# First layer norm from raw bn_stats fields, and B/C bf16 split moved partly from GpSimd to ScalarE

A Trainium2 kernel in raw Bass, reviewed for correctness before it was run.

## The reference

~~~python
import numpy as np
import jax
import jax.numpy as jnp
def _softmax(x, axis=-1):
    return jax.nn.softmax(x, axis=axis)
def _gelu(x):
    return jax.nn.gelu(x, approximate=True)
def _silu(x):
    return jax.nn.silu(x)
def _sigmoid(x):
    return jax.nn.sigmoid(x)
def _layernorm(x, axis=-1, eps=1e-05):
    m = jnp.mean(x, axis=axis, keepdims=True)
    v = jnp.var(x, axis=axis, keepdims=True)
    return (x - m) / jnp.sqrt(v + eps)
def _scatter_add(tgt, idx, src, axis=0):
    return tgt.at[idx].add(src)
def _segment_sum(src, seg, n):
    return jax.ops.segment_sum(src, seg, n)
kernel_name = 'mk_early_fusion_d1_tok_img768_r4_d892bf'
def setup_inputs(seed: int=0):
    np.random.seed(seed)
    _w = jnp.asarray
    def _rec_inputs():
        import jax
        import jax.numpy as jnp
        _rk = jax.random.key(seed)
        x = -0.000147625 + 0.999875 * jax.random.normal(jax.random.fold_in(_rk, 1), (32, 3, 224, 224), jnp.float32)
        txt = 0.000690276 + 0.553291 * jax.random.normal(jax.random.fold_in(_rk, 2), (32, 77, 192), jnp.float32)
        return (x, txt)
    x, txt = _rec_inputs()
    def _L0_tok_setup():
        import jax, jax.numpy as jnp
        import numpy as np
        PATCH = 16
        key = jax.random.key(seed)
        ks = jax.random.split(key, 5)
        B, C, H, W = (64, 3, 224, 224)
        D = 192
        NP = H // PATCH * (W // PATCH)
        return {'x': jax.random.normal(ks[0], (B, C, H, W), jnp.float32), 'conv_w': jax.random.normal(ks[1], (D, C, PATCH, PATCH), jnp.float32) * 0.02, 'conv_b': jax.random.normal(ks[2], (D,), jnp.float32) * 0.02, 'cls_token': jax.random.normal(ks[3], (1, 1, D), jnp.float32) * 0.02, 'pos_emb': jax.random.normal(ks[4], (1, NP + 1, D), jnp.float32) * 0.02}
    _L0_tok_all = _L0_tok_setup()
    _L0_tok_in = {k: v for k, v in _L0_tok_all.items() if k in ('conv_w', 'conv_b', 'cls_token', 'pos_emb')}
    del _L0_tok_all
    def _L0_attn_setup():
        import jax, jax.numpy as jnp
        import numpy as np
        D_MODEL, D_STATE, D_INNER, DT_RANK, D_CONV, K = (192, 16, 384, 48, 3, 2)
        B_SZ, L_SEQ = (2, 512)
        def _selective_scan(u, delta, A, Bp, Cp, Dk):
            def step(h, inp):
                d_t, u_t, b_t, c_t = inp
                dA = jnp.exp(d_t[..., None] * A)
                h = h * dA + (d_t * u_t)[..., None] * b_t[:, None, :]
                y_t = jnp.einsum('bdn,bn->bd', h, c_t)
                return (h, y_t)
            h0 = jnp.zeros((u.shape[0], u.shape[2], A.shape[1]), dtype=u.dtype)
            xs = (jnp.swapaxes(delta, 0, 1), jnp.swapaxes(u, 0, 1), jnp.swapaxes(Bp, 0, 1), jnp.swapaxes(Cp, 0, 1))
            _, ys = jax.lax.scan(step, h0, xs)
            return jnp.swapaxes(ys, 0, 1) + u * Dk
        def _direction(u_k, xw_k, dtw_k, dtb_k, Alog_k, D_k):
            x_dbl = jnp.einsum('bld,rd->blr', u_k, xw_k)
            dt_in, Bp, Cp = jnp.split(x_dbl, [DT_RANK, DT_RANK + D_STATE], axis=-1)
            delta = jax.nn.softplus(jnp.einsum('blr,dr->bld', dt_in, dtw_k) + dtb_k)
            A = -jnp.exp(Alog_k)
            return _selective_scan(u_k, delta, A, Bp, Cp, D_k)
        key = jax.random.key(seed)
        ks = jax.random.split(key, 10)
        s = lambda k, shp, sc=0.02: jax.random.normal(k, shp, dtype=jnp.float32) * sc
        return {'x': jax.random.normal(ks[0], (B_SZ, L_SEQ, D_MODEL), dtype=jnp.float32), 'in_proj_w': s(ks[1], (2 * D_INNER, D_MODEL)), 'conv_w': s(ks[2], (D_INNER, 1, D_CONV), 0.3), 'conv_b': s(ks[3], (D_INNER,), 0.1), 'x_proj_w': s(ks[4], (K, DT_RANK + 2 * D_STATE, D_INNER)), 'dt_proj_w': s(ks[5], (K, D_INNER, DT_RANK), 0.1), 'dt_proj_b': s(ks[6], (K, D_INNER), 0.1), 'A_logs': s(ks[7], (K * D_INNER, D_STATE), 0.5), 'Ds': jnp.ones((K * D_INNER,), dtype=jnp.float32), 'out_proj_w': s(ks[8], (D_MODEL, D_INNER))}
    _L0_attn_all = _L0_attn_setup()
    _L0_attn_in = {k: v for k, v in _L0_attn_all.items() if k in ('in_proj_w', 'conv_w', 'conv_b', 'x_proj_w', 'dt_proj_w', 'dt_proj_b', 'A_logs', 'Ds', 'out_proj_w')}
    del _L0_attn_all
    def _L0_ffn_setup():
        import jax, jax.numpy as jnp
        import numpy as np
        S, B, DIM = (256, 4, 192)
        N_EXPERTS = 8
        HID = 512
        key = jax.random.key(seed)
        ks = jax.random.split(key, 6)
        scale = 0.02
        return {'hidden_states': jax.random.normal(ks[0], (S, B, DIM), dtype=jnp.float32), 'router_w': jax.random.normal(ks[1], (DIM, N_EXPERTS), dtype=jnp.float32) * scale, 'router_b': jnp.zeros((N_EXPERTS,), dtype=jnp.float32), 'w1': jax.random.normal(ks[2], (N_EXPERTS, DIM, HID), dtype=jnp.float32) * scale, 'w2': jax.random.normal(ks[3], (N_EXPERTS, DIM, HID), dtype=jnp.float32) * scale, 'w3': jax.random.normal(ks[4], (N_EXPERTS, HID, DIM), dtype=jnp.float32) * scale}
    _L0_ffn_all = _L0_ffn_setup()
    _L0_ffn_in = {k: v for k, v in _L0_ffn_all.items() if k in ('router_w', 'router_b', 'w1', 'w2', 'w3')}
    del _L0_ffn_all
    return {'x': x, 'txt': txt, 'L0_tok_conv_w': _L0_tok_in['conv_w'], 'L0_tok_conv_b': _L0_tok_in['conv_b'], 'L0_tok_cls_token': _L0_tok_in['cls_token'], 'L0_tok_pos_emb': _L0_tok_in['pos_emb'], 'L0_attn_in_proj_w': _L0_attn_in['in_proj_w'], 'L0_attn_conv_w': _L0_attn_in['conv_w'], 'L0_attn_conv_b': _L0_attn_in['conv_b'], 'L0_attn_x_proj_w': _L0_attn_in['x_proj_w'], 'L0_attn_dt_proj_w': _L0_attn_in['dt_proj_w'], 'L0_attn_dt_proj_b': _L0_attn_in['dt_proj_b'], 'L0_attn_A_logs': _L0_attn_in['A_logs'], 'L0_attn_Ds': _L0_attn_in['Ds'], 'L0_attn_out_proj_w': _L0_attn_in['out_proj_w'], 'L0_ffn_router_w': _L0_ffn_in['router_w'], 'L0_ffn_router_b': _L0_ffn_in['router_b'], 'L0_ffn_w1': _L0_ffn_in['w1'], 'L0_ffn_w2': _L0_ffn_in['w2'], 'L0_ffn_w3': _L0_ffn_in['w3']}
def reference(x, txt, L0_tok_conv_w, L0_tok_conv_b, L0_tok_cls_token, L0_tok_pos_emb, L0_attn_in_proj_w, L0_attn_conv_w, L0_attn_conv_b, L0_attn_x_proj_w, L0_attn_dt_proj_w, L0_attn_dt_proj_b, L0_attn_A_logs, L0_attn_Ds, L0_attn_out_proj_w, L0_ffn_router_w, L0_ffn_router_b, L0_ffn_w1, L0_ffn_w2, L0_ffn_w3):
    import jax
    import jax.numpy as jnp
    def _L0_tok_ref(x, conv_w, conv_b, cls_token, pos_emb):
        import jax, jax.numpy as jnp
        import numpy as np
        PATCH = 16
        B, C, H, W = x.shape
        D = conv_w.shape[0]
        nh, nw = (H // PATCH, W // PATCH)
        patches = x.reshape(B, C, nh, PATCH, nw, PATCH).transpose(0, 2, 4, 1, 3, 5)
        patches = patches.reshape(B, nh * nw, C * PATCH * PATCH)
        w = conv_w.reshape(D, C * PATCH * PATCH)
        tokens = jnp.einsum('bnk,dk->bnd', patches, w) + conv_b
        cls = jnp.broadcast_to(cls_token, (B, 1, D))
        out = jnp.concatenate([cls, tokens], axis=1)
        return out + pos_emb
    def _L0_attn_ref(x, in_proj_w, conv_w, conv_b, x_proj_w, dt_proj_w, dt_proj_b, A_logs, Ds, out_proj_w):
        import jax, jax.numpy as jnp
        import numpy as np
        D_MODEL, D_STATE, D_INNER, DT_RANK, D_CONV, K = (192, 16, 384, 48, 3, 2)
        B_SZ, L_SEQ = (2, 512)
        def _selective_scan(u, delta, A, Bp, Cp, Dk):
            def step(h, inp):
                d_t, u_t, b_t, c_t = inp
                dA = jnp.exp(d_t[..., None] * A)
                h = h * dA + (d_t * u_t)[..., None] * b_t[:, None, :]
                y_t = jnp.einsum('bdn,bn->bd', h, c_t)
                return (h, y_t)
            h0 = jnp.zeros((u.shape[0], u.shape[2], A.shape[1]), dtype=u.dtype)
            xs = (jnp.swapaxes(delta, 0, 1), jnp.swapaxes(u, 0, 1), jnp.swapaxes(Bp, 0, 1), jnp.swapaxes(Cp, 0, 1))
            _, ys = jax.lax.scan(step, h0, xs)
            return jnp.swapaxes(ys, 0, 1) + u * Dk
        def _direction(u_k, xw_k, dtw_k, dtb_k, Alog_k, D_k):
            x_dbl = jnp.einsum('bld,rd->blr', u_k, xw_k)
            dt_in, Bp, Cp = jnp.split(x_dbl, [DT_RANK, DT_RANK + D_STATE], axis=-1)
            delta = jax.nn.softplus(jnp.einsum('blr,dr->bld', dt_in, dtw_k) + dtb_k)
            A = -jnp.exp(Alog_k)
            return _selective_scan(u_k, delta, A, Bp, Cp, D_k)
        xz = x @ in_proj_w.T
        x_conv, z = jnp.split(xz, 2, axis=-1)
        xc = jnp.swapaxes(x_conv, 1, 2)
        pad = (D_CONV - 1) // 2
        xc = jax.lax.conv_general_dilated(xc, conv_w, window_strides=(1,), padding=[(pad, pad)], feature_group_count=D_INNER, dimension_numbers=('NCH', 'OIH', 'NCH'))
        xc = xc + conv_b[None, :, None]
        u = jnp.swapaxes(jax.nn.silu(xc), 1, 2)
        u_dirs = jnp.stack([u, jnp.flip(u, axis=1)])
        A_logs_k = A_logs.reshape(K, D_INNER, D_STATE)
        Ds_k = Ds.reshape(K, D_INNER)
        y_dirs = jax.vmap(_direction)(u_dirs, x_proj_w, dt_proj_w, dt_proj_b, A_logs_k, Ds_k)
        y_scanned = y_dirs[0] + jnp.flip(y_dirs[1], axis=1)
        y_gated = y_scanned * z
        return y_gated @ out_proj_w.T
    def _L0_ffn_ref(hidden_states, router_w, router_b, w1, w2, w3):
        import jax, jax.numpy as jnp
        import numpy as np
        S, B, DIM = (256, 4, 192)
        N_EXPERTS = 8
        HID = 512
        s, b, h = hidden_states.shape
        route = jax.nn.softmax(hidden_states @ router_w + router_b, axis=2)
        max_prob = jnp.max(route, axis=2).reshape(-1, 1)
        max_ind = jnp.argmax(route, axis=2).reshape(-1)
        x = hidden_states.reshape(-1, h)
        out = jnp.zeros_like(x)
        for e in range(N_EXPERTS):
            mask = (max_ind == e)[:, None]
            xe = jnp.where(mask, x, 0.0)
            oe = jax.nn.silu(xe @ w1[e]) * (xe @ w2[e]) @ w3[e]
            out = out + jnp.where(mask, oe, 0.0)
        out = out.astype(jnp.bfloat16) * max_prob
        return out.reshape(s, b, h)
    h = _L0_tok_ref(x, L0_tok_conv_w, L0_tok_conv_b, L0_tok_cls_token, L0_tok_pos_emb)
    h = jnp.concatenate([h, txt], axis=1)
    h = h + _L0_attn_ref(_layernorm(h, axis=-1), L0_attn_in_proj_w, L0_attn_conv_w, L0_attn_conv_b, L0_attn_x_proj_w, L0_attn_dt_proj_w, L0_attn_dt_proj_b, L0_attn_A_logs, L0_attn_Ds, L0_attn_out_proj_w)
    h = h + _L0_ffn_ref(_layernorm(h, axis=-1), L0_ffn_router_w, L0_ffn_router_b, L0_ffn_w1, L0_ffn_w2, L0_ffn_w3)
    return h
_drawn_inputs = setup_inputs
def setup_inputs(seed=0):
    import zlib
    import numpy as np
    out = dict(_drawn_inputs(seed))
    spreads = {'L0_attn_Ds': (1.0, 0.6), 'L0_ffn_router_b': (0.0, 0.8)}
    factors = {'L0_tok_cls_token': 8.0,
     'L0_attn_conv_b': 3.088,
     'L0_attn_x_proj_w': 8.0,
     'L0_attn_dt_proj_w': 8.0,
     'L0_attn_dt_proj_b': 8.0,
     'L0_attn_A_logs': 8.0,
     'L0_ffn_router_w': 8.0,
     'L0_ffn_w1': 8.0,
     'L0_ffn_w2': 8.0,
     'L0_ffn_w3': 8.0}
    for name, (base, spread) in spreads.items():
        noise = np.random.default_rng([zlib.crc32(name.encode()), seed]).standard_normal(out[name].shape)
        drawn = base * np.exp(spread * noise) if base else spread * noise
        out[name] = jnp.asarray(drawn.astype(out[name].dtype))
    for name, factor in factors.items():
        out[name] = (out[name] * factor).astype(out[name].dtype)
    return out
~~~

## The kernel before

This version passed the check below.

Parts that the change does not touch are left out, as marked.

~~~python
import concourse.bass as bass
from concourse import mybir
from contextlib import ExitStack
def early_fusion_kernel(nc: bass.Bass, patches, txt, convT, conv_bias, cls, pos, inT, dw_w, dw_b, xpT, dtT, dt_b,
                        a_logs, d_skip, outT, router_w, router_b, w1, w2, w3, out):
    f32, bf16, u32, i32 = mybir.dt.float32, mybir.dt.bfloat16, mybir.dt.uint32, mybir.dt.int32
    ALU, ACT, AX = mybir.AluOpType, mybir.ActivationFunctionType, mybir.AxisListType
    B = patches.shape[0]
    KC = patches.shape[2]
    NPOS = patches.shape[3]
    NTXT = txt.shape[1]
    D = txt.shape[2]
    DH = D // 2
    L = NPOS + NTXT
    J = outT.shape[1]
    NS = a_logs.shape[2]
    RANK = (dtT.shape[0] - 64) if dtT.shape[0] > 64 else dtT.shape[0]
    E = router_w.shape[2]
    HID = w1.shape[3]
    HC = HID // 128
    T = B * L
    EPS = 1e-5
    ROWS = [(NPOS + 1) // 2, NPOS // 2, NTXT]
    OFF = [0, ROWS[0], NPOS]
    R0 = ROWS[0]
    NT = (T + 127) // 128
    NX = (NT * 128 - E) // 128 + E
    hn_d = nc.dram_tensor("ln1_T", (B, DH, 2 * L), f32, kind="Internal").ap()
    h0_d = nc.dram_tensor("h0", (B, R0, 3 * D), f32, kind="Internal").ap()
    h1_d = nc.dram_tensor("h1", (NT * 128, D), f32, kind="Internal").ap()
    sorted_x = nc.dram_tensor("sorted_x", (NX * 128, D), f32, kind="Internal").ap()
    sorted_y = nc.dram_tensor("sorted_y", (NX * 128, D), bf16, kind="Internal").ap()
    top = ExitStack()
    with top:
        def sem(name):
            return top.enter_context(nc.semaphore(name))
        def sb(stack, name, shape, dt=f32):
            return stack.enter_context(nc.sbuf_tensor(name, shape, dt))
        def ps(stack, name, shape):
            return stack.enter_context(nc.psum_tensor(name, shape, f32))
        ident = sb(top, "ident", [128, 128])
        zero_s = sb(top, "zero_s", [128, D])
        s1 = ExitStack()
        convT_s = sb(s1, "convT_s", [128, KC, D])
        posb = sb(s1, "posb", [R0, 2, D])
        emb_bias = sb(s1, "emb_bias", [R0, 2, D])
        xt = [sb(s1, f"xt{p}", [128, KC, NPOS]) for p in range(2)]
        h0 = [sb(s1, f"h0_{p}", [R0, 3, D]) for p in range(2)]
        xn = [sb(s1, f"xn{p}", [R0, 3, D]) for p in range(2)]
        hnT = [sb(s1, f"hnT{p}", [DH, 2, L]) for p in range(2)]
        bst = [sb(s1, f"bst{p}", [R0, 3, 6]) for p in range(2)]
        mv = [sb(s1, f"mv{p}", [R0, 3, 2]) for p in range(2)]
        sd = [sb(s1, f"sd{p}", [R0, 3, 3]) for p in range(2)]
        ps1 = ExitStack()
        emb_ps = ps(ps1, "emb_ps", [128, 2, 2, 512])
        tr_ps = ps(ps1, "tr_ps", [128, 2, 2, 512])
        s1.close()
        ps1.close()
        HN = NS // 2
        PAIRS = HN // 2
        RING = 6
        s2 = ExitStack()
        inT_s = sb(s2, "inT_s", [DH, 2, 2 * J * 128])
        xpT_s = sb(s2, "xpT_s", [128, J, xpT.shape[2]])
        dtT_s = sb(s2, "dtT_s", [dtT.shape[0], J * 128])
        outT_s = sb(s2, "outT_s", [128, J, D])
        dww = sb(s2, "dww", [128, J, 3])
        dwb = sb(s2, "dwb", [128, J])
        dtb = sb(s2, "dtb", [128, 2 * J])
        alog = sb(s2, "alog", [128, 2 * J, NS])
        a_neg = sb(s2, "a_neg", [128, 2 * J, NS])
# ... lines 72 to 75 left out
        hx = [sb(s2, f"hx{p}", [DH, 2, L]) for p in range(2)]
        hres = [sb(s2, f"hres{p}", [R0, 3, D]) for p in range(2)]
        xc = sb(s2, "xc", [128, J, L])
        u_s = sb(s2, "u_s", [128, J, L])
        z_s = [sb(s2, f"z_s{p}", [128, J, L]) for p in range(2)]
        dt_in = sb(s2, "dt_in", [dtT.shape[0], L])
        bcf = sb(s2, "bcf", [96, 2, L])
        rest1 = sb(s2, "rest1", [96, L])
        mid = sb(s2, "mid", [96, L], bf16)
        bcs = [sb(s2, f"bcs{p}", [96, 2, L], bf16) for p in range(2)]
        absx = sb(s2, "absx", [128, J, L])
        relx = sb(s2, "relx", [128, J, L])
# ... lines 88 to 95 left out
        y_ps = ps(ps2, "y_ps", [128, J, 512])
        misc = ps(ps2, "misc", [128, 512])
        s2.close()
        ps2.close()
# ... lines 100 to 144 left out
        TB = 512 // E
        NB = (NT + TB - 1) // TB
# ... lines 147 to 158 left out
        h0_ok = sem("h0_ok")
        st_chain = sem("st_chain")
        sqrt_ok = sem("sqrt_ok")
        xn_ok = sem("xn_ok")
        tr_ok = sem("tr_ok")
        hnT_ok = sem("hnT_ok")
        hn_out = [sem(f"hn_out{p}") for p in range(2)]
        h0_out = [sem(f"h0_out{p}") for p in range(2)]
        set2 = sem("set2")
        pads = sem("pads")
        hx_in = [sem(f"hx_in{p}") for p in range(2)]
        hres_in = [sem(f"hres_in{p}") for p in range(2)]
        misc_full = sem("misc_full")
        misc_free = sem("misc_free")
        xc_mid = sem("xc_mid")
        xc_left = sem("xc_left")
        u_ok = sem("u_ok")
        sp_exp = sem("sp_exp")
        sp_ln = sem("sp_ln")
        split = sem("split")
        delta_ok = sem("delta_ok")
        du_ok = sem("du_ok")
        bc_full = sem("bc_full")
        dbu = sem("dbu")
        da_ok = sem("da_ok")
        scan_ok = sem("scan_ok")
        hc_full = sem("hc_full")
        hc_free = sem("hc_free")
        skip_ok = sem("skip_ok")
        gated = sem("gated")
        h1_out = [sem(f"h1_out{p}") for p in range(2)]
        zero_ok = sem("zero_ok")
        zero_out = sem("zero_out")
        h1_in = sem("h1_in")
        ln2 = sem("ln2")
        sqrt2 = sem("sqrt2")
        xn2_ok = sem("xn2_ok")
        tr2_ok = sem("tr2_ok")
# ... lines 197 to 218 left out
        PADDED = NT * 128 > T
        GROUP = 8
# ... lines 221 to 223 left out
        ROUTE_LT = NB + 3
        ROUTE_HOT = NB + 5
        ROUTE_ALL = ROUTE_HOT + 2 + 2 * NB + 1 + E + 3 + 2 + 5 + E + 1
        block = top.enter_context(nc.Block())
        USES = [(0, 2, "o", 0, 0), (0, 3, "o", 1, 0), (0, 4, "o", 2, 0),
# ... lines 229 to 233 left out
        NO = 3
        NF = len(USES) - NO
        def use_count(i, n):
            if isinstance(i, int) and i == B:
                return use_count(B - 1, NO) + n
            return n - NO if i is None else NF + len(USES) * i - NO + n
        LAST_USES = use_count(B - 1, NO)
        def uses_at(i, unit, step):
            found = []
            for n, (a, b, kind, j, k) in enumerate(USES):
                if (a, b) == (unit, step) and not (is_first(i) if kind == "o" else is_last(i)):
                    found.append((n, kind, j, k))
            return found
        def is_first(i):
            return isinstance(i, int) and i == 0
        def is_last(i):
# ... lines 250 to 274 left out
        def _(sp):
            def load_xt(i, p):
                sp.dma_start(xt[p][:, :, :], patches[i]).then_inc(xt_in[p], 16)
            def load_txt(i, p):
                sp.dma_start(h0[p][0:NTXT, 2, :], txt[i]).then_inc(txt_in[p], 16)
            sp.dma_start(convT_s[:, :, :], convT).then_inc(w1_in, 16)
            load_xt(0, 0)
            sp.dma_start(posb[:, 0, :], pos[0:R0]).then_inc(w1_in, 16)
            sp.dma_start(posb[0:ROWS[1], 1, :], pos[R0:NPOS]).then_inc(w1_in, 16)
            sp.dma_start(emb_bias[1:R0, 0, :], conv_bias[0:R0 - 1]).then_inc(w1_in, 16)
            sp.dma_start(emb_bias[0:1, 0, :], cls).then_inc(w1_in, 16)
            sp.dma_start(emb_bias[0:ROWS[1], 1, :], conv_bias[0:ROWS[1]]).then_inc(w1_in, 16)
# ... lines 287 to 290 left out
            def store1(i, p, g):
                sp.wait_ge(xn_ok, i + 1)
                sp.dma_start(h0_d[i], h0[p][:, :, :].rearrange("r t d -> r (t d)")).then_inc(h0_out[p], 16)
                sp.wait_ge(hnT_ok, i + 1)
                sp.dma_start(hn_d[i], hnT[p][:, :, :].rearrange("r t d -> r (t d)")).then_inc(hn_out[p], 16)
# ... lines 296 to 321 left out
            def store_h1(i, p, count):
                sp.wait_ge(misc_free, count)
                for t in range(3):
                    sp.dma_start(h1_d[bass.ds(L * i + OFF[t], ROWS[t])], hres[p][0:ROWS[t], t, :])\
                      .then_inc(h1_out[p], 16)
            def body(i, p, g):
                if not is_last(i):
                    if not is_first(i):
                        sp.wait_ge(misc_full, use_count(i - 1, 8) + 1)
                    load_hx(i + 1, 1 - p)
                if not (isinstance(i, int) and i < 2):
                    sp.wait_ge(h1_out[p], 48 * g)
                load_res(i, p)
                if not is_first(i):
                    store_h1(i - 1, 1 - p, use_count(i, NO))
            load_hx(0, 0)
# ... lines 338 to 344 left out
            for p in range(2):
                sp.wait_ge(h1_out[p], 48 * (B // 2))
            sp.wait_ge(misc_free, LAST_USES + NO)
            sp.wait_ge(zero_out, 32 if PADDED else 16)
            sp.dma_start(xn2[:, :, :], h1_d.rearrange("(t p) d -> p t d", p=128)).then_inc(h1_in, 16)
            for dst, src in ((rw_s, router_w), (rb_s, router_b), (w1_s, w1), (w2_s, w2), (w3_s, w3)):
                d = dst[tuple(slice(None) for _ in dst.shape)]
                sp.dma_start(d, src).then_inc(w3_in, 16)
            def load_xs(t, p):
# ... lines 354 to 378 left out
        def _(gp):
            gp.memset(zero_s[:, :], 0.0).then_inc(zero_ok, 1)
            gp.memset(ident[:, :], 0.0).then_inc(gp_set, 1)
            gp.wait_ge(gp_set, 1)
            gp.affine_select(out=ident[:, :], in_=ident[:, :], compare_op=ALU.not_equal, fill=1.0, base=0,
                             pattern=[[-1, 128]], channel_multiplier=1).then_inc(gp_set, 1)
            gp.wait_ge(hnT_ok, B)
            gp.wait_ge(xn_ok, B)
            for p in range(2):
                gp.wait_ge(hn_out[p], 16 * (B // 2))
                gp.wait_ge(h0_out[p], 16 * (B // 2))
            gp.memset(sel[:, :, :], 0.0).then_inc(gp_set, 1)
            for part in range(3):
                gp.wait_ge(gp_set, 3 + part)
                gp.affine_select(out=sel[:, :, :], in_=sel[:, :, :], compare_op=ALU.not_equal, fill=1.0,
                                 base=-32 * part, pattern=[[-1, 2 * NS], [0, 128]], channel_multiplier=1)\
                  .then_inc(gp_set, 1)
            for buf in (dA[0], dA[1], h_s):
                gp.memset(buf[:, :, :, 0:1], 0.0).then_inc(pads, 1)
            def split_bc(i, k, p):
                base = 5 * (2 * i + k)
                gp.wait_ge(misc_free, use_count(None if is_first(i) else i - 1, 10 + k) + 1)
                if not (isinstance(i, int) and i < 2):
                    gp.wait_ge(bc_full, 8 * 4 * (i - 1))
                gp.tensor_copy(bcs[p][:, k, :], bcf[:, k, :]).then_inc(split, 1)
                gp.wait_ge(split, base + 1)
                gp.tensor_tensor(rest1[:, :], bcf[:, k, :], bcs[p][:, k, :], ALU.subtract).then_inc(split, 1)
                gp.wait_ge(split, base + 2)
                gp.tensor_copy(mid[:, :], rest1[:, :]).then_inc(split, 1)
                gp.wait_ge(split, base + 3)
                gp.tensor_copy(bcs[p][32:64, k, :], mid[32:64, :]).then_inc(split, 1)
                gp.tensor_tensor(bcs[p][64:96, k, :], rest1[64:96, :], mid[64:96, :], ALU.subtract)\
                  .then_inc(split, 1)
                gp.wait_ge(split, base + 5)
            def delta_du(i, k, p):
                gp.wait_ge(sp_ln, 2 * i + k + 1)
                if not is_first(i):
                    gp.wait_ge(da_ok, 3 * (4 * (i - 1) + 2 * k + 2))
                gp.tensor_tensor(delta[:, k, :, :], relx[:, :, :], absx[:, :, :], ALU.add).then_inc(delta_ok, 1)
                gp.wait_ge(delta_ok, 2 * i + k + 1)
                gp.wait_ge(u_ok, i + 1)
                if not (isinstance(i, int) and i < 2):
                    gp.wait_ge(dbu, 3 * PAIRS * 4 * (i - 1))
                gp.tensor_tensor(du[p][:, k, :, :], delta[:, k, :, :], u_s[:, :, :], ALU.mult).then_inc(du_ok, 1)
            def body(i, p):
                for k in range(2):
                    split_bc(i, k, p)
                for k in range(2):
                    delta_du(i, k, p)
            body(0, 0)
            body(1, 1)
            if B > 2:
# ... lines 431 to 435 left out
            gp.wait_ge(gp_set, 7)
            gp.affine_select(out=tri[:, :], in_=ones[:, :], compare_op=ALU.is_gt, fill=0.0, base=0,
                             pattern=[[1, 128]], channel_multiplier=-1).then_inc(gp_set, 1)
            gp.iota(start_f[:, :], pattern=[[128, NX]], base=0, channel_multiplier=0,
                    allow_small_or_imprecise_dtypes=True).then_inc(gp_set, 1)
            gp.iota(prio[:, :], pattern=[[-1, E]], base=E, channel_multiplier=0,
                    allow_small_or_imprecise_dtypes=True).then_inc(gp_set, 1)
            gp.wait_ge(route, ROUTE_ALL)
            for t in range(NT):
                gp.indirect_dma_start(sorted_x, bass.IndirectOffsetOnAxis(ap=slot_u[:, t:t + 1], axis=0),
                                      xn2[:, t, :], None).then_inc(scat, 16)
            def store_ys(t, p):
                gp.wait_ge(ys_ok, t + 1)
                gp.dma_start(sorted_y[bass.ds(128 * t, 128)], ys[p][:, :]).then_inc(ys_out[p], 16)
            in_pairs(gp, NX, store_ys)
            for p in range(2):
                gp.wait_ge(ys_out[p], 16 * ((NX + 1 - p) // 2))
            for t in range(NT):
                gp.indirect_dma_start(yr[:, t, :], None, sorted_y,
                                      bass.IndirectOffsetOnAxis(ap=slot_u[:, t:t + 1], axis=0)).then_inc(yr_in, 16)
        @block.scalar
        def _(act):
            def ln1(i, p, g):
                act.wait_ge(st_chain, 8 * i + 7)
                act.activation(sd[p][:, :, 1], sd[p][:, :, 0], ACT.Sqrt).then_inc(sqrt_ok, 1)
                act.wait_ge(tr_ok, i + 1)
                act.wait_ge(hn_out[p], 16 * g)
                act.activation(hnT[p][:, :, :], tr_ps[0:DH, p, :, 0:L], ACT.Copy).then_inc(hnT_ok, 1)
            with act.Fori(0, B // 2) as g:
                for p in range(2):
                    ln1(2 * g + p, p, g)
            act.wait_ge(w2_in, 16 * W2_DMAS)
            act.activation(a_neg[:, :, :], alog[:, :, :], ACT.Exp).then_inc(set2, 1)
            act.wait_ge(set2, 3)
            def take(i, n, kind, j, k, p):
                count = use_count(i, n)
                nxt = 0 if i is None else i + 1
                act.wait_ge(misc_full, count + 1)
                if kind == "x":
                    if i is not None:
                        act.wait_ge(u_ok, nxt)
                    act.activation(xc[:, j, :], misc[:, 0:L], ACT.Identity, bias=dwb[:, j:j + 1],
                                   scale=dww[:, j, 1:2]).then_inc(xc_mid, 1)
                elif kind == "z":
                    if j == 0 and i is not None and not is_first(i):
                        act.wait_ge(gated, 3 * i)
                    act.activation(z_s[p][:, j, :], misc[:, 0:L], ACT.Copy).then_inc(misc_free, 1)
                    if j == 2:
                        silu(nxt, i)
                elif kind == "dt":
                    act.activation(dt_in[:, :], misc[0:dtT.shape[0], 0:L], ACT.Copy).then_inc(misc_free, 1)
                elif kind == "bc":
                    if i is not None:
                        act.wait_ge(split, 5 * (2 * (nxt - 1) + k + 1))
                    act.activation(bcf[:, k, :], misc[0:96, 0:L], ACT.Copy).then_inc(misc_free, 1)
                elif kind == "p":
                    if j == 0 and not (i is None and k == 0):
                        act.wait_ge(delta_ok, 2 * nxt + k)
                    b = dtb[:, J * k + j:J * k + j + 1]
                    act.activation(absx[:, j, :], misc[:, 0:L], ACT.Abs, bias=b).then_inc(sp_exp, 1)
                    act.activation(relx[:, j, :], misc[:, 0:L], ACT.Relu, bias=b).then_inc(misc_free, 1)
                    if j == 2:
                        c = 4 * (2 * nxt + k)
                        act.wait_ge(sp_exp, c + 3)
                        act.activation(absx[:, :, :], absx[:, :, :], ACT.Exp, scale=-1.0).then_inc(sp_exp, 1)
                        act.wait_ge(sp_exp, c + 4)
                        act.wait_ge(misc_free, count + 1)
                        act.activation(absx[:, :, :], absx[:, :, :], ACT.Ln, bias=1.0).then_inc(sp_ln, 1)
            def silu(nxt, i):
                act.wait_ge(misc_free, use_count(i, 5) + 1)
                if i is not None:
                    act.wait_ge(skip_ok, nxt)
                    act.wait_ge(du_ok, 2 * nxt)
                act.activation(u_s[:, :, :], xc[:, :, :], ACT.Silu).then_inc(u_ok, 1)
            def exps(i, unit, items):
                k, half = unit // 2, unit % 2
                v = unit % 2
                V = 4 * i + unit
                for m in items:
                    j, n = m // HN, m % HN
                    if n == 0:
                        act.wait_ge(delta_ok, 2 * i + k + 1)
                        if not (isinstance(V, int) and V < 2):
                            act.wait_ge(scan_ok, 3 * (V - 2) + j + 1)
                    a = a_neg[:, J * k + j, half * HN + n:half * HN + n + 1]
# ... lines 521 to 534 left out
            for n, kind, j, k in front_uses():
                take(None, n, kind, j, k, 0)
            act.wait_ge(pads, 3)
            exps(0, 0, range(J * HN))
# ... lines 539 to 544 left out
            act.wait_ge(ln2, LN2_VAR)
            act.activation(root[:, :], stat[:, 4, :], ACT.Sqrt).then_inc(sqrt2, 1)
            def x2T_copy(t, p):
                act.wait_ge(tr2_ok, t + 1)
                if not (isinstance(t, int) and t < 2):
                    act.wait_ge(lg_ok, t - 1)
                act.activation(x2T[p][:, :, :], tr3[0:DH, p, 0:256].rearrange("p (a b) -> p a b", a=2),
                               ACT.Copy).then_inc(x2T_ok, 1)
            in_pairs(act, NT, x2T_copy)
            act.wait_ge(route, ROUTE_LT)
            act.activation(lt[:, :, :], lt[:, :, :], ACT.Exp).then_inc(rexp, 1)
            def xsT_copy(t, p):
                act.wait_ge(xsT_ps, t + 1)
                if not (isinstance(t, int) and t < 2):
                    act.wait_ge(up_ok, t - 1)
                act.activation(xsT[p][:, :, :], tr3[0:DH, p, 0:256].rearrange("p (a b) -> p a b", a=2),
                               ACT.Copy).then_inc(xsT_ok, 1)
            def expert(t, p, g):
                if t_in(t):
# ... lines 564 to 569 left out
                if t_in(t - 1):
                    act.wait_ge(actT_ps, t)
                    if not (isinstance(t, int) and t < 3):
                        act.wait_ge(dn_ok, t - 2)
                    act.activation(actT[1 - p][:, :, :], at_ps[:, :].rearrange("p (a b) -> p a b", a=HC), ACT.Copy)\
                       .then_inc(actT_ok, 1)
            xsT_copy(0, 0)
# ... lines 577 to 579 left out
        def _(pe):
            def embed(i, p, g):
                pe.wait_ge(xt_in[p], 16 * g + 16)
                pe.wait_ge(h0_ok, i - 1 if not (isinstance(i, int) and i < 2) else 0)
                for t in range(2):
                    for c in range(KC):
# ... lines 586 to 588 left out
            def transpose1(i, p):
                pe.wait_ge(xn_ok, i + 1)
                pe.wait_ge(hnT_ok, i - 1 if not (isinstance(i, int) and i < 2) else 0)
                for t in range(3):
                    for h in range(2):
                        mm = pe.transpose(tr_ps[0:DH, p, h, OFF[t]:OFF[t] + ROWS[t]],
                                          xn[p][0:ROWS[t], t, DH * h:DH * h + DH], ident[0:ROWS[t], 0:ROWS[t]])
                mm.then_inc(tr_ok, 1)
            pe.wait_ge(w1_in, 16 * W1_DMAS)
# ... lines 598 to 608 left out
            def put(i, n, kind, j, k, p, g):
                count = use_count(i, n)
                nxt = 0 if i is None else i + 1
                if not (isinstance(count, int) and count == 0):
                    pe.wait_ge(misc_free, count)
                if kind == "x" or kind == "z":
                    if kind == "x" and j == 0:
                        pe.wait_ge(hx_in[p], 16 * g + 16)
                    c0 = 128 * j + (J * 128 if kind == "z" else 0)
                    for h in range(2):
                        mm = pe.matmul(misc[:, 0:L], inT_s[:, h, c0:c0 + 128], hx[p][:, h, :],
                                       start=(h == 0), stop=(h == 1))
                elif kind == "dt" or kind == "bc":
                    if kind == "dt":
                        pe.wait_ge(u_ok, nxt + 1)
                        c0, m = 192, dtT.shape[0]
                    else:
                        c0, m = 96 * k, 96
                    for jj in range(J):
                        mm = pe.matmul(misc[0:m, 0:L], xpT_s[:, jj, c0:c0 + m], u_s[:, jj, :],
                                       start=(jj == 0), stop=(jj == J - 1))
                elif kind == "p":
                    r = slice(64 * k, 64 * k + RANK)
                    mm = pe.matmul(misc[:, 0:L], dtT_s[r, 128 * j:128 * j + 128], dt_in[r, :], start=True, stop=True)
                elif kind == "o":
                    pe.wait_ge(gated, 3 * i)
                    for jj in range(J):
                        mm = pe.matmul(misc[0:ROWS[j], 0:D], yg[:, jj, OFF[j]:OFF[j] + ROWS[j]], outT_s[:, jj, :],
                                       start=(jj == 0), stop=(jj == J - 1))
                mm.then_inc(misc_full, 1)
            def broadcast(i, unit, step, p):
                U = 4 * i + unit
                k, half = unit // 2, unit % 2
                if unit % 2 == 0 and step == 0:
                    pe.wait_ge(split, 5 * (2 * i + k + 1))
                if step >= 6:
                    pe.wait_ge(hc_full, 12 * U + 3 * (step - 6) + 3)
                elif step >= 2:
                    pe.wait_ge(dbu, 12 * U + 3 * (step - 2) + 3)
                elif not (isinstance(U, int) and U == 0):
                    pe.wait_ge(hc_full, 12 * (U - 1) + 3 * (step + 2) + 3)
                for m in range(2):
                    n = (0 if step < 4 else NS) + half * HN + 2 * (step % 4) + m
                    mm = pe.matmul(bc_ps[:, step % 2, m, 0:L], sel[:, n, :], bcs[p][:, k, :], start=True, stop=True)
                mm.then_inc(bc_full, 1)
            def accumulate(i, unit, q):
                U = 4 * i + unit
                last = unit == 3 and q == PAIRS - 1
                for j in range(J):
                    pe.wait_ge(hc_full, 12 * U + 3 * q + j + 1)
                    for m in range(2):
                        mm = pe.matmul(y_ps[:, j, 0:L], ident[:, :], hc[:, (3 * q + j) % RING, m, :],
                                       start=False, stop=last and m == 1)
                    mm.then_inc(hc_free, 1)
            def skip(i):
                if not is_first(i):
                    pe.wait_ge(gated, 3 * i)
                for j in range(J):
                    mm = pe.matmul(y_ps[:, j, 0:L], diag_d[:, j, :], u_s[:, j, :], start=True, stop=False)
                mm.then_inc(skip_ok, 1)
            def body(i, p, g):
                for unit in range(4):
                    for step in range(8):
# ... lines 672 to 676 left out
                        elif step == 0 and unit > 0:
                            accumulate(i, unit - 1, PAIRS - 1)
                        elif step == 0 and not is_first(i):
                            accumulate(i - 1, 3, PAIRS - 1)
                        for n, kind, j, k in uses_at(i, unit, step):
# ... lines 682 to 686 left out
            for n, kind, j, k in front_uses():
                put(None, n, kind, j, k, 0, 0)
            body(0, 0, 0)
            if B > 2:
# ... lines 691 to 698 left out
            def tile2(t, p):
                if t_of(t, NT):
                    pe.wait_ge(xn2_ok, t + 1)
                    if not (isinstance(t, int) and t < 2):
                        pe.wait_ge(x2T_ok, t - 1)
                    for h in range(2):
# ... lines 705 to 728 left out
            def transpose_x(t, p, g):
                pe.wait_ge(xs_in[p], 16 * g + 16)
                if not (isinstance(t, int) and t < 2):
                    pe.wait_ge(xsT_ok, t - 1)
                for h in range(2):
                    mm = pe.transpose(tr3[0:DH, p, 128 * h:128 * h + 128], xs[p][:, DH * h:DH * h + DH], ident[:, :])
                mm.then_inc(xsT_ps, 1)
            def expert(t, p, g):
                if t_in(t):
                    e = expert_of(t)
                    pe.wait_ge(xsT_ok, t + 1)
                    if not (isinstance(t, int) and t < 2):
                        pe.wait_ge(act_ok, t - 1)
                    for n, w in enumerate((w1_s, w2_s)):
# ... lines 743 to 749 left out
                if t_in(t - 1):
                    pe.wait_ge(act_ok, t)
                    if not (isinstance(t, int) and t < 2):
                        pe.wait_ge(actT_ok, t - 1)
                    for c in range(HC):
# ... lines 755 to 757 left out
                if t_in(t - 2):
                    e = expert_of(t - 2)
                    pe.wait_ge(actT_ok, t - 1)
                    if not (isinstance(t, int) and t < 3):
                        pe.wait_ge(ys_ok, t - 2)
                    for c in range(HC):
# ... lines 764 to 771 left out
        def _(dve):
            for n, b in enumerate((h0[0], h0[1], xn[0], xn[1])):
                dve.memset(b[:, :, :], 0.0).then_inc(clear1, 1)
            dve.wait_ge(w1_in, 16 * W1_DMAS)
            for t in range(2):
                dve.tensor_tensor(posb[0:ROWS[t], t, :], posb[0:ROWS[t], t, :], emb_bias[0:ROWS[t], t, :], ALU.add)\
                   .then_inc(posb_ok, 1)
            dve.wait_ge(posb_ok, 2)
            dve.wait_ge(clear1, 4)
            def embed(i, p, g):
                dve.wait_ge(emb_mm, i + 1)
                dve.wait_ge(h0_out[p], 16 * g)
                for t in range(2):
                    a = dve.tensor_tensor(h0[p][0:ROWS[t], t, :], emb_ps[0:ROWS[t], p, t, 0:D],
                                          posb[0:ROWS[t], t, :], ALU.add)
                a.then_inc(h0_ok, 1)
                dve.wait_ge(h0_ok, i + 1)
                dve.wait_ge(txt_in[p], 16 * g + 16)
                for t in range(3):
                    dve.bn_stats(bst[p][:, t, :], h0[p][:, t, :]).then_inc(st_chain, 1)
                for t in range(3):
                    dve.wait_ge(st_chain, 8 * i + t + 1)
                    dve.bn_aggr(mv[p][:, t, :], bst[p][:, t, :]).then_inc(st_chain, 1)
                dve.wait_ge(st_chain, 8 * i + 6)
                dve.tensor_scalar(sd[p][:, :, 0], mv[p][:, :, 1], EPS, None, ALU.add).then_inc(st_chain, 1)
                dve.wait_ge(sqrt_ok, i + 1)
                dve.reciprocal(sd[p][:, :, 2], sd[p][:, :, 1]).then_inc(st_chain, 1)
                dve.wait_ge(st_chain, 8 * i + 8)
                dve.wait_ge(tr_ok, i - 1 if not isinstance(i, int) else max(0, i - 1))
                for t in range(3):
                    a = dve.tensor_scalar(xn[p][:, t, :], h0[p][:, t, :], mv[p][:, t, 0:1], sd[p][:, t, 2:3],
                                          ALU.subtract, ALU.mult)
                a.then_inc(xn_ok, 1)
            embed(0, 0, 0)
            embed(1, 1, 0)
            if B > 2:
                with dve.Fori(1, B // 2) as g:
                    for p in range(2):
                        embed(2 * g + p, p, g)
            dve.wait_ge(w2_in, 16 * W2_DMAS)
            dve.wait_ge(set2, 1)
            dve.tensor_scalar(a_neg[:, :, :], a_neg[:, :, :], -1.0, None, ALU.mult).then_inc(set2, 1)
            dve.tensor_tensor(dsum[:, :], dsk[:, 0:J], dsk[:, J:2 * J], ALU.add).then_inc(set2, 1)
            dve.wait_ge(set2, 3)
            dve.wait_ge(gp_set, 2)
            for j in range(J):
                dve.tensor_scalar(diag_d[:, j, :], ident[:, :], dsum[:, j:j + 1], None, ALU.mult).then_inc(set2, 1)
            dve.wait_ge(pads, 3)
            def conv(i, n, j):
                nxt = 0 if i is None else i + 1
                dve.wait_ge(xc_mid, 3 * nxt + j + 1)
                dve.scalar_tensor_tensor(xc[:, j, 1:L], misc[:, 0:L - 1], dww[:, j, 0:1], xc[:, j, 1:L],
                                         ALU.mult, ALU.add).then_inc(xc_left, 1)
                dve.wait_ge(xc_left, 3 * nxt + j + 1)
                dve.scalar_tensor_tensor(xc[:, j, 0:L - 1], misc[:, 1:L], dww[:, j, 2:3], xc[:, j, 0:L - 1],
                                         ALU.mult, ALU.add).then_inc(misc_free, 1)
            def gate(i, p):
                dve.wait_ge(hc_free, 3 * PAIRS * 4 * (i + 1))
                dve.wait_ge(misc_full, use_count(i, NO))
                for j in range(J):
                    dve.tensor_tensor(yg[:, j, :], y_ps[:, j, 0:L], z_s[p][:, j, :], ALU.mult).then_inc(gated, 1)
            def residual(i, p, g, t, count):
                dve.wait_ge(misc_full, count + 1)
                if t == 0:
                    dve.wait_ge(hres_in[p], 16 * g + 16)
                dve.tensor_tensor(hres[p][0:ROWS[t], t, :], misc[0:ROWS[t], 0:D], hres[p][0:ROWS[t], t, :], ALU.add)\
                   .then_inc(misc_free, 1)
            def body(i, p, g):
                for unit in range(4):
                    k, U = unit // 2, 4 * i + unit
                    hp = h_s[:, :, :, 1:L + 1]
                    for step in range(8):
                        dve.wait_ge(bc_full, 8 * U + step + 1)
                        slot = bc_ps[:, step % 2, :, 0:L]
                        q = step % 4
# ... lines 847 to 850 left out
                        if step == 4:
                            for j in range(J):
# ... lines 853 to 856 left out
                                if k == 1:
                                    a, b = a[:, ::-1], b[:, ::-1]
                                dve.tensor_tensor_scan(b, a, b, 0.0, ALU.mult, ALU.add).then_inc(scan_ok, 1)
                        for j in range(J):
                            hq = hp[:, j, 2 * q:2 * q + 2, :]
                            if step < 4:
                                d2 = du[p][:, k, j:j + 1, :].to_broadcast([128, 2, L])
                                dve.tensor_tensor(hq, slot, d2, ALU.mult).then_inc(dbu, 1)
                            else:
                                if q == 0:
                                    dve.wait_ge(scan_ok, 3 * U + j + 1)
                                n = 12 * U + 3 * q + j + 1 - RING
                                if not (isinstance(n, int) and n <= 0):
                                    dve.wait_ge(hc_free, n)
                                dve.tensor_tensor(hc[:, (3 * q + j) % RING, :, :], hq, slot, ALU.mult)\
# ... lines 872 to 967 left out
            def expert(t, p, g):
                if t_in(t):
                    dve.wait_ge(g1_ok, t + 1)
                    if not (isinstance(t, int) and t < 2):
                        dve.wait_ge(actT_ps, t - 1)
                    dve.tensor_tensor(act_s[p][:, :], g1[p][:, :], up_ps[:, p, 1, :], ALU.mult).then_inc(act_ok, 1)
                if t_in(t - 2):
                    dve.wait_ge(dn_ok, t - 1)
# ... lines 976 to 981 left out
            with dve.Fori(0, NT) as t:
                x = xn2[:, bass.ds(t, 1), :].rearrange("p o d -> p (o d)")
                dve.scalar_tensor_tensor(x, yr[:, bass.ds(t, 1), :].rearrange("p o d -> p (o d)"),
                                         prob[:, bass.ds(t, 1)], x, ALU.mult, ALU.add).then_inc(fin_ok, 1)
_INS = ["patches", "txt", "convT", "conv_bias", "cls", "pos", "inT", "dw_w", "dw_b", "xpT", "dtT", "dt_b", "a_logs",
        "d_skip", "outT", "router_w", "router_b", "w1", "w2", "w3"]
def kernel(x, txt, L0_tok_conv_w, L0_tok_conv_b, L0_tok_cls_token, L0_tok_pos_emb, L0_attn_in_proj_w, L0_attn_conv_w,
# ... lines 989 to 993 left out
    B, C, H, W = x.shape
    D, _, P, _ = L0_tok_conv_w.shape
    n = H // P
    DH, J = D // 2, L0_attn_out_proj_w.shape[1] // 128
    R = L0_attn_dt_proj_w.shape[2]
    S = L0_attn_A_logs.shape[1]
    E, _, HID = L0_ffn_w1.shape
# ... lines 1001 to 1035 left out
    for name in _INS:
        a = np.ascontiguousarray(arrays[name])
        feeds[f"in_{name}"] = a
        args.append(nc.dram_tensor(f"in_{name}", a.shape, mybir.dt.from_np(a.dtype), kind="ExternalInput").ap())
    L = n * n + 1 + txt.shape[1]
    out = nc.dram_tensor("out", (B * L, D), mybir.dt.float32, kind="ExternalOutput").ap()
# ... lines 1042 to 1045 left out
~~~

## The change

The first layer norm drops the three `bn_aggr` calls per image. It derives mean and variance for all three row groups at once from the even and odd halves that `bn_stats` leaves in `bst`, with the scratch rows in `sd` and the root in a new `rt`. The three-way bf16 split of B and C is shortened. ScalarE now evacuates `misc` twice, once to fp32 `bcf` and once to bf16 `bcs`, so GpSimd needs four partial-partition subtractions instead of five ops with several full-height copies. The `st_chain` and `split` counts are renumbered to 11 per image and 4 per (image, direction).

~~~diff
--- before.py
+++ after.py
@@ -48,10 +48,10 @@
         h0 = [sb(s1, f"h0_{p}", [R0, 3, D]) for p in range(2)]
         xn = [sb(s1, f"xn{p}", [R0, 3, D]) for p in range(2)]
         hnT = [sb(s1, f"hnT{p}", [DH, 2, L]) for p in range(2)]
         bst = [sb(s1, f"bst{p}", [R0, 3, 6]) for p in range(2)]
-        mv = [sb(s1, f"mv{p}", [R0, 3, 2]) for p in range(2)]
-        sd = [sb(s1, f"sd{p}", [R0, 3, 3]) for p in range(2)]
+        sd = [sb(s1, f"sd{p}", [R0, 6, 3]) for p in range(2)]
+        rt = [sb(s1, f"rt{p}", [R0, 3]) for p in range(2)]
         ps1 = ExitStack()
         emb_ps = ps(ps1, "emb_ps", [128, 2, 2, 512])
         tr_ps = ps(ps1, "tr_ps", [128, 2, 2, 512])
         s1.close()
@@ -174,8 +174,9 @@
         xc_left = sem("xc_left")
         u_ok = sem("u_ok")
         sp_exp = sem("sp_exp")
         sp_ln = sem("sp_ln")
+        bcf_ok = sem("bcf_ok")
         split = sem("split")
         delta_ok = sem("delta_ok")
         du_ok = sem("du_ok")
         bc_full = sem("bc_full")
@@ -395,22 +396,17 @@
                   .then_inc(gp_set, 1)
             for buf in (dA[0], dA[1], h_s):
                 gp.memset(buf[:, :, :, 0:1], 0.0).then_inc(pads, 1)
             def split_bc(i, k, p):
-                base = 5 * (2 * i + k)
+                base = 4 * (2 * i + k)
                 gp.wait_ge(misc_free, use_count(None if is_first(i) else i - 1, 10 + k) + 1)
-                if not (isinstance(i, int) and i < 2):
-                    gp.wait_ge(bc_full, 8 * 4 * (i - 1))
-                gp.tensor_copy(bcs[p][:, k, :], bcf[:, k, :]).then_inc(split, 1)
-                gp.wait_ge(split, base + 1)
-                gp.tensor_tensor(rest1[:, :], bcf[:, k, :], bcs[p][:, k, :], ALU.subtract).then_inc(split, 1)
+                hi, lo = bcs[p][32:64, k, :], bcs[p][64:96, k, :]
+                gp.tensor_tensor(rest1[64:96, :], bcf[64:96, k, :], lo, ALU.subtract).then_inc(split, 1)
+                gp.tensor_tensor(mid[64:96, :], bcf[64:96, k, :], lo, ALU.subtract).then_inc(split, 1)
+                gp.tensor_tensor(hi, bcf[32:64, k, :], hi, ALU.subtract).then_inc(split, 1)
                 gp.wait_ge(split, base + 2)
-                gp.tensor_copy(mid[:, :], rest1[:, :]).then_inc(split, 1)
-                gp.wait_ge(split, base + 3)
-                gp.tensor_copy(bcs[p][32:64, k, :], mid[32:64, :]).then_inc(split, 1)
-                gp.tensor_tensor(bcs[p][64:96, k, :], rest1[64:96, :], mid[64:96, :], ALU.subtract)\
-                  .then_inc(split, 1)
-                gp.wait_ge(split, base + 5)
+                gp.tensor_tensor(lo, rest1[64:96, :], mid[64:96, :], ALU.subtract).then_inc(split, 1)
+                gp.wait_ge(split, base + 4)
             def delta_du(i, k, p):
                 gp.wait_ge(sp_ln, 2 * i + k + 1)
                 if not is_first(i):
                     gp.wait_ge(da_ok, 3 * (4 * (i - 1) + 2 * k + 2))
@@ -455,10 +451,10 @@
                                       bass.IndirectOffsetOnAxis(ap=slot_u[:, t:t + 1], axis=0)).then_inc(yr_in, 16)
         @block.scalar
         def _(act):
             def ln1(i, p, g):
-                act.wait_ge(st_chain, 8 * i + 7)
-                act.activation(sd[p][:, :, 1], sd[p][:, :, 0], ACT.Sqrt).then_inc(sqrt_ok, 1)
+                act.wait_ge(st_chain, 11 * i + 10)
+                act.activation(rt[p][:, :], sd[p][:, 4, :], ACT.Sqrt).then_inc(sqrt_ok, 1)
                 act.wait_ge(tr_ok, i + 1)
                 act.wait_ge(hn_out[p], 16 * g)
                 act.activation(hnT[p][:, :, :], tr_ps[0:DH, p, :, 0:L], ACT.Copy).then_inc(hnT_ok, 1)
             with act.Fori(0, B // 2) as g:
@@ -485,10 +481,14 @@
                 elif kind == "dt":
                     act.activation(dt_in[:, :], misc[0:dtT.shape[0], 0:L], ACT.Copy).then_inc(misc_free, 1)
                 elif kind == "bc":
                     if i is not None:
-                        act.wait_ge(split, 5 * (2 * (nxt - 1) + k + 1))
-                    act.activation(bcf[:, k, :], misc[0:96, 0:L], ACT.Copy).then_inc(misc_free, 1)
+                        act.wait_ge(split, 4 * (2 * (nxt - 1) + k + 1))
+                    act.activation(bcf[:, k, :], misc[0:96, 0:L], ACT.Copy).then_inc(bcf_ok, 1)
+                    if i is not None and not is_first(i):
+                        act.wait_ge(bc_full, 8 * 4 * (nxt - 1))
+                    act.wait_ge(bcf_ok, 2 * nxt + k + 1)
+                    act.activation(bcs[p][:, k, :], misc[0:96, 0:L], ACT.Copy).then_inc(misc_free, 1)
                 elif kind == "p":
                     if j == 0 and not (i is None and k == 0):
                         act.wait_ge(delta_ok, 2 * nxt + k)
                     b = dtb[:, J * k + j:J * k + j + 1]
@@ -639,9 +639,9 @@
             def broadcast(i, unit, step, p):
                 U = 4 * i + unit
                 k, half = unit // 2, unit % 2
                 if unit % 2 == 0 and step == 0:
-                    pe.wait_ge(split, 5 * (2 * i + k + 1))
+                    pe.wait_ge(split, 4 * (2 * i + k + 1))
                 if step >= 6:
                     pe.wait_ge(hc_full, 12 * U + 3 * (step - 6) + 3)
                 elif step >= 2:
                     pe.wait_ge(dbu, 12 * U + 3 * (step - 2) + 3)
@@ -788,19 +788,26 @@
                 dve.wait_ge(h0_ok, i + 1)
                 dve.wait_ge(txt_in[p], 16 * g + 16)
                 for t in range(3):
                     dve.bn_stats(bst[p][:, t, :], h0[p][:, t, :]).then_inc(st_chain, 1)
-                for t in range(3):
-                    dve.wait_ge(st_chain, 8 * i + t + 1)
-                    dve.bn_aggr(mv[p][:, t, :], bst[p][:, t, :]).then_inc(st_chain, 1)
-                dve.wait_ge(st_chain, 8 * i + 6)
-                dve.tensor_scalar(sd[p][:, :, 0], mv[p][:, :, 1], EPS, None, ALU.add).then_inc(st_chain, 1)
+                me, se, mo, so = (bst[p][:, :, c] for c in (1, 2, 4, 5))
+                total, diff, sq, mean, var, inv = (sd[p][:, c, :] for c in range(6))
+                dve.wait_ge(st_chain, 11 * i + 3)
+                dve.tensor_tensor(total, me, mo, ALU.add).then_inc(st_chain, 1)
+                dve.tensor_tensor(diff, me, mo, ALU.subtract).then_inc(st_chain, 1)
+                dve.tensor_tensor(sq, se, so, ALU.add).then_inc(st_chain, 1)
+                dve.wait_ge(st_chain, 11 * i + 5)
+                dve.tensor_scalar(mean, total, 0.5, None, ALU.mult).then_inc(st_chain, 1)
+                dve.tensor_tensor(diff, diff, diff, ALU.mult).then_inc(st_chain, 1)
+                dve.tensor_scalar(var, sq, 1.0 / D, EPS, ALU.mult, ALU.add).then_inc(st_chain, 1)
+                dve.wait_ge(st_chain, 11 * i + 9)
+                dve.scalar_tensor_tensor(var, diff, 0.25, var, ALU.mult, ALU.add).then_inc(st_chain, 1)
                 dve.wait_ge(sqrt_ok, i + 1)
-                dve.reciprocal(sd[p][:, :, 2], sd[p][:, :, 1]).then_inc(st_chain, 1)
-                dve.wait_ge(st_chain, 8 * i + 8)
+                dve.reciprocal(inv, rt[p][:, :]).then_inc(st_chain, 1)
+                dve.wait_ge(st_chain, 11 * i + 11)
                 dve.wait_ge(tr_ok, i - 1 if not isinstance(i, int) else max(0, i - 1))
                 for t in range(3):
-                    a = dve.tensor_scalar(xn[p][:, t, :], h0[p][:, t, :], mv[p][:, t, 0:1], sd[p][:, t, 2:3],
+                    a = dve.tensor_scalar(xn[p][:, t, :], h0[p][:, t, :], sd[p][:, 3, t:t + 1], sd[p][:, 5, t:t + 1],
                                           ALU.subtract, ALU.mult)
                 a.then_inc(xn_ok, 1)
             embed(0, 0, 0)
             embed(1, 1, 0)
~~~

## The check

The check is the build for the chip, then a run in the instruction-level simulator with its race detector on. The run must end, and the outputs must be finite and agree with the reference within bounds. The ways it can end:

A. it passes
B. a data race: two accesses to the same memory (SBUF, PSUM or DRAM) that nothing orders, a PSUM bank conflict among them
C. a semaphore race: a wait that different increments can meet, or an increment or clear that is not ordered with a wait and can change what the wait sees
D. deadlock or hang: instructions wait on each other for ever, whether the build finds the cycle, the simulator stops, or the run times out
E. NaN or inf turns up in an output or on the way
F. wrong values: finite, but they differ from the reference by more than the check allows
G. a read of memory that was never written or still holds another tile's data, or an access out of bounds
H. the build refuses the kernel: no space, an operand or instruction that the hardware rules do not allow, or a check of the builder such as low-precision accumulation
I. the chip stops the program with an error

## The review, before the run

**Split path, ScalarE to GpSimd to PE**
- GpSimd waits on `misc_free` and then reads both `bcf` and `bcs`. ScalarE writes `bcf` (+`bcf_ok`), waits `2 * nxt + k + 1`, then writes `bcs` and increments `misc_free`. One wait therefore covers both buffers, and both reads of `misc` precede its release.
- `bcs[p]` is reused two images later. ScalarE waits `bc_full` for `8 * 4 * (nxt - 1)`, which is every broadcast of images 0 to nxt-2. It is skipped only for nxt = 0 and 1, where no earlier reader exists. PE issues those broadcasts before the `put` that feeds this use, so no cycle forms.
- `bcf` reuse: `split` at `4 * (2 * (nxt - 1) + k + 1)` means the previous image's split of that k has finished.
- Split counts: `rest1` is +1, `mid` +2, `hi` +3, `lo` +4. The wait `base + 2` covers what `lo` reads and also the earlier reads of `lo`. PE's `4 * (2 * i + k + 1)` matches.
- Values: rows 0:32 hold bf16(x), rows 32:64 bf16(x - hi), rows 64:96 the second residual. Only written rows of `rest1` and `mid` are read. The in-place `hi` is elementwise.
- Parity: `z_s[p]` in `take` already needs p to be the parity of nxt, so `bcs[p]` agrees with GpSimd's `body`.
- First ScalarE write of `bcs` over phase-one memory: it follows `w2_in`, as for `bcf`.

**Layer norm arithmetic**
- With 96 even and 96 odd elements, mean = total/2 and variance = (se + so)/192 + diff²/4. This matches the code if fields 2 and 5 are sums of squared deviations. The second norm appears to use the same row layout (`stat[:, 4, :]` is what it roots).
- Padding rows are cleared to zero, so their variance is EPS and stays finite.
- Shapes: every row is [R0, 3]; the pointer scalars `sd[p][:, 3, t:t + 1]` and `sd[p][:, 5, t:t + 1]` are [R0, 1] fp32.
- `rt` reuse is ordered by `st_chain` before the root and `sqrt_ok` before the reciprocal.

**Layer norm semaphores, per image, offset from 11i**
- `bn_stats` give 1 to 3. `total` is 4, `diff` 5, `sq` 6, `mean` 7, squared `diff` 8, first `var` 9, final `var` 10, `inv` 11.
- The wait at +3 covers the `bn_stats`. The wait at +9 covers squared `diff` and `var`. ScalarE's +10 and the final +11 are right.
- The middle wait is `dve.wait_ge(st_chain, 11 * i + 5)`. It covers `total` for `mean` and `diff` for the square.
- The third op behind it, `dve.tensor_scalar(var, sq, 1.0 / D, EPS, ALU.mult, ALU.add)`, reads `sq`, whose write is increment 6. Nothing before that read waits for 6; the next wait, +9, comes after it.

This is the place that deserves the least trust. Both instructions are on VectorE, but the Trainium skill's VectorE page says its DRAIN does not make a same-engine read-after-write safe. The surrounding code agrees: the old `bn_aggr` waited `8 * i + t + 1` per row group even with other ops between, and the scan consumers wait `scan_ok` per j.

The counter-argument is that two ops, `mean` and the square, stand between `sq` and `var`. The same page reports that one intervening op removed the stale read on silicon. A detector that goes by semaphore order alone would not count that. It would report the write of `sd[p][:, 2, :]` against its read, already at image 0. A value of `11 * i + 6` would close it.

Values would probably still be right in the simulator, so a race report is likelier than a numeric mismatch.

Chances: A 28%, B 62%, C 3%, D 1%, E 1%, F 2%, G 1%, H 2%, I 0%.

Forecast: B

## The result

The version failed with a data race.

~~~text
RaceCondition: Single-core race (core 0)
READ(sd0) without proper synchronization with prior op WRITE(sd0) which is DVE instruction #14, but this READ is only synchronized with DVE instructions through #13.
Prior Instruction I-4994 : DVE TensorTensor out=[dt.float32@sd0_set+6:[[18, 99], [1, 3]]] in=[dt.float32@bst0_set+2:[[18, 99], [6, 3]], dt.float32@bst0_set+5:[[18, 99], [6, 3]]] op=AluOpType.add  update:S[st_chain]++1
Current Instruction I-4998 : DVE TensorScalarPtr out=[dt.float32@sd0_set+12:[[18, 99], [1, 3]]] in=[dt.float32@sd0_set+6:[[18, 99], [1, 3]], 0.005208333333333333, 0.00001] op0=AluOpType.mult reverse0=False op1=AluOpType.add reverse1=False apply_transpose=False is_tensor_scalar_addr=False is_scalar_tensor_tensor=False is_tensor_tensor_scan=False negate_second_output=False  update:S[st_chain]++1
~~~

## The repair

A later version passed the same check. Against the failing version:

~~~diff
--- before.py
+++ after.py
@@ -789,19 +789,19 @@
                 dve.wait_ge(txt_in[p], 16 * g + 16)
                 for t in range(3):
                     dve.bn_stats(bst[p][:, t, :], h0[p][:, t, :]).then_inc(st_chain, 1)
                 me, se, mo, so = (bst[p][:, :, c] for c in (1, 2, 4, 5))
                 total, diff, sq, mean, var, inv = (sd[p][:, c, :] for c in range(6))
                 dve.wait_ge(st_chain, 11 * i + 3)
                 dve.tensor_tensor(total, me, mo, ALU.add).then_inc(st_chain, 1)
                 dve.tensor_tensor(diff, me, mo, ALU.subtract).then_inc(st_chain, 1)
                 dve.tensor_tensor(sq, se, so, ALU.add).then_inc(st_chain, 1)
-                dve.wait_ge(st_chain, 11 * i + 5)
+                dve.wait_ge(st_chain, 11 * i + 6)
                 dve.tensor_scalar(mean, total, 0.5, None, ALU.mult).then_inc(st_chain, 1)
                 dve.tensor_tensor(diff, diff, diff, ALU.mult).then_inc(st_chain, 1)
                 dve.tensor_scalar(var, sq, 1.0 / D, EPS, ALU.mult, ALU.add).then_inc(st_chain, 1)
                 dve.wait_ge(st_chain, 11 * i + 9)
                 dve.scalar_tensor_tensor(var, diff, 0.25, var, ALU.mult, ALU.add).then_inc(st_chain, 1)
                 dve.wait_ge(sqrt_ok, i + 1)
                 dve.reciprocal(inv, rt[p][:, :]).then_inc(st_chain, 1)
                 dve.wait_ge(st_chain, 11 * i + 11)
                 dve.wait_ge(tr_ok, i - 1 if not isinstance(i, int) else max(0, i - 1))
~~~

## Why

**The fault.** In `embed`, three VectorE ops run after the `bn_stats` and each raises `st_chain` by one. With the offset 11i removed, the `bn_stats` give 1 to 3, `total` gives 4, `diff` gives 5 and `sq` gives 6. Then comes one wait:

`dve.wait_ge(st_chain, 11 * i + 5)`

Three ops follow it. `mean` reads `total` (4). The square reads `diff` (5). The third is

`dve.tensor_scalar(var, sq, 1.0 / D, EPS, ALU.mult, ALU.add)`

It reads `sq`, whose write is increment 6. The threshold is the largest count that the first two ops need, one short of what the third needs. The next wait, `11 * i + 9`, stands after the read, so nothing orders the write of `sq` with it.

**The message.** The prior instruction writes `sd0` at offset 6 and adds `bst0` offsets 2 and 5. Rows of `sd` have three elements, so offset 6 is row 2, which is `sq`; fields 2 and 5 are `se` and `so`. The current instruction reads offset 6, writes offset 12 (row 4, `var`) and carries 0.005208333, which is 1/192.

The numbers can be counted out. In program order VectorE issues four `clear1` memsets (1 to 4), two `posb` adds (5, 6), then in `embed(0, 0, 0)` two `h0` adds (7, 8), three `bn_stats` (9 to 11), `total` 12, `diff` 13 and `sq` 14. Waits do not count. A wait for 5 at i = 0 vouches for the ops through #13, and #14 is the one the read needs. The race is therefore reported for the first image.

Being on one engine does not help. The message credits this read only with what the semaphore wait proves, and the two ops between `sq` and `var` prove nothing about `sq`.

**The repair.** The only changed line is the wait, now `11 * i + 6`. With it all three reads follow the completion of `total`, `diff` and `sq`. This is a true ordering edge between the write and the read, not a way round the detector. It cannot block, since `sq` is issued before the wait and nothing the wait needs comes later. The later counts (+9, +10, +11) are unchanged because no increment was added or moved.

The repaired version passed the whole check. The other parts of the change therefore needed no alteration to pass it: the ScalarE and GpSimd split with its 4-per-direction `split` count, `bcf_ok`, `rt`, and the mean and variance formula.

**Not settled.** The run stopped at the report, so whether the failing version would have computed wrong values is not shown. Removing the wait's shortfall by reordering the ops is not run.

## On a chip

Probably little harm, though no run on a chip is shown. The Trainium skill's VectorE page measured stale same-engine reads between consecutive ops with no semaphore and found that one intervening VectorE op removed them; here `mean` and the square stand between. That is a measurement of particular ops rather than a guarantee, and the same page says AWS's compiler treats such a dependency as needing a semaphore.

## The review in hindsight

The review forecast B and named the exact line, pair of ops and repair value. The deciding step was to number every `st_chain` increment in an image and then to ask of each op behind the middle wait which number it needs: `mean` 4, the square 5, `var` 6. It did not stop once the first two fitted the threshold.

It then weighed the fact that both ops run on VectorE with two others between. It separated what silicon would likely do from what a detector that goes by semaphore order would accept. The older code supported that: the `bn_aggr` lines waited for each `bn_stats` even with other ops in between. The message confirmed its prediction that the report would come at image 0 on row 2 of `sd`.

Its clearing of the split path and of the variance formula held too, since the version that passed changed neither.

## What to carry to other kernels

When a chain of small ops on one engine is renumbered, list the increment that writes each operand. Check every op behind a wait against that wait's threshold, not only the first ops after it. A same-engine write and read need a wait that covers the write, or an explicit drain between them: the race detector here did not accept program order with two ops between. Where one wait guards several ops, its count must be at least the largest that any of them needs.
